# A change to a kernel

A Trainium2 kernel in raw Bass. Each change is traced through the code before it is run; then its result is given, and at the end why.

## The inputs

The reference program's inputs, by name, type and shape:

~~~text
x: float32 [8, 256, 128]
ctx_768: float32 [8, 1601, 96]
L0_attn_norm_w: float32 [128]
L0_attn_Wq: float32 [128, 128]
L0_attn_bq: float32 [128]
L0_attn_Wk: float32 [128, 128]
L0_attn_bk: float32 [128]
L0_attn_Wv: float32 [128, 128]
L0_attn_bv: float32 [128]
L0_attn_Wo: float32 [128, 128]
L0_attn_bo: float32 [128]
L0_xattn_Wq: float32 [128, 128]
L0_xattn_bq: float32 [128]
L0_xattn_Wkv: float32 [96, 256]
L0_xattn_bkv: float32 [256]
L0_xattn_Wo: float32 [128, 128]
L0_xattn_bo: float32 [128]
L0_ffn_positions: int32 [128]
L0_ffn_theta: float32 [32]
L0_ffn_gamma1: float32 [128]
L0_ffn_gamma2: float32 [128]
L0_ffn_q_w: float32 [128, 1024]
L0_ffn_q_b: float32 [1024]
L0_ffn_k_w: float32 [128, 1024]
L0_ffn_k_b: float32 [1024]
L0_ffn_v_w: float32 [128, 1024]
L0_ffn_v_b: float32 [1024]
L0_ffn_o_w: float32 [1024, 128]
L0_ffn_o_b: float32 [128]
L0_ffn_router_w: float32 [128, 31]
L0_ffn_router_b: float32 [31]
L0_ffn_sh_w1: float32 [128, 128]
L0_ffn_sh_b1: float32 [128]
L0_ffn_sh_w2: float32 [128, 128]
L0_ffn_sh_b2: float32 [128]
L0_ffn_re_w1: float32 [31, 128, 128]
L0_ffn_re_b1: float32 [31, 128]
L0_ffn_re_w2: float32 [31, 128, 128]
L0_ffn_re_b2: float32 [31, 128]
~~~

## The kernel

This version passes the check below. Parts that the changes do not touch are left out, as marked.

~~~python
import concourse.bass as bass
from concourse import mybir
from contextlib import ExitStack
F32 = mybir.dt.float32
BF16 = mybir.dt.bfloat16
ACT = mybir.ActivationFunctionType
ALU = mybir.AluOpType
AX = mybir.AxisListType
P = 128
B, T, D = 8, 256, 128
QT = T // P
H, HD = 16, D // 16
G, GH = 4, 4
SKV, DC = 1601, 96
MASKED = -1.0e30
PRODUCTS = [(0, 0), (0, 1), (0, 2), (1, 0), (1, 1), (2, 0)]
NP = len(PRODUCTS)
TWO_ONES = 1.0019378662109375
SHIFT_ROW = NP * HD
def build(nc, a, out):
    ctx = ExitStack()
    with ctx:
        def sb(name, shape, dt=F32):
            return ctx.enter_context(nc.sbuf_tensor(name, shape, dt))
        def sem(name):
            return ctx.enter_context(nc.semaphore(name))
        t = dict(
            x=sb("x_sb", [P, B * QT, D]),
            ident=sb("ident", [P, P]), identb=sb("identb", [P, P], BF16),
            mask_qk0=sb("mask_qk0", [P, 4, P], BF16), mask_qk1=sb("mask_qk1", [P, 2, 2 * P], BF16),
# ... lines 31 to 36 stand in the diff
                 msq=sb("msq", [P, QT]), rstd=sb("rstd", [P, QT]), xn=sb("xn", [P, QT, D]),
                 xr=sb("xr", [P, QT, D]), spare=sb("spare", [P, 1]))
        psum = ctx.enter_context(nc.psum_tensor("psum", [P, 8, 512], F32))
        own = SelfLoads(a, sb, sem)
        setup(nc, a, t, sem, own)
        tables = RotaryTables(nc, a, sb, sem)
        cross = CrossLoads(a, sb, sem)
        self_attention(nc, a, t, psum, s, tables, cross, own)
        tables.allocate_weights(sb, sem)
        cross_attention(nc, a, t, psum, s, cross, tables)
        t["an_cur"] = sb("an_cur", [P, QT, D])
        an_all = sb("an_all", [P, B * QT, D])
        experts_pre = ExpertLoads(a, sb, sem)
        rotary_attention(nc, a, t, psum, s, an_all, tables, experts_pre)
        d = dict(an=an_all, anT=sb("anT", [P, B * T]), gatesT=sb("gatesT", [32, B * T]), b1T=sb("b1T", [P, 32]), b2=experts_pre.b2,
                 gates=nc.dram_tensor("gates", [32, B * T], F32, kind="Internal").ap(), stored=sem("gates_stored"))
        gates_of_experts(nc, a, t, psum, d, experts_pre)
        experts(nc, a, t, psum, d, out, experts_pre)
def setup(nc, a, t, sem, own):
    with nc.Block() as block:
        x_loaded, cleared, idents = sem("x_loaded"), sem("cleared"), sem("idents")
        @block.sync
        def _(sp):
            sp.dma_start(t["x"][:], a["x"].rearrange("b (q p) d -> p (b q) d", p=P)).then_inc(x_loaded, 16)
            own.load(sp)
            sp.wait_ge(x_loaded, 16)
        @block.vector
        def _(dve):
            for name in ("ident", "identb", "mask_qk0", "mask_qk1", "mask_kq0", "mask_kq1"):
                nc.vector.memset(t[name][:], 0.0).then_inc(cleared, 1)
            nc.vector.memset(t["neg_half"][:], -0.5)
            nc.vector.memset(t["qst"].bitcast(F32)[:], 0.0)
            nc.vector.memset(t["kst"].bitcast(F32)[:, :, 0:T], TWO_ONES)
        @block.gpsimd
        def _(pool):
            pool.wait_ge(cleared, 6)
            for name in ("ident", "identb"):
# ... lines 74 to 81 left out
            nc.gpsimd.memset(t["kst"].bitcast(F32)[:, :, T:(SKV + 1) // 2], TWO_ONES)
# ... lines 83 to 89 left out
        ins = nc.vector.bn_aggr(s["mv"][:, q, :], s["stats"][:, q, :])
    link(ins)
    nc.vector.tensor_scalar_add(s["ve"][:], s["mv"][:, :, 1], eps).then_inc(var_ready, 1)
def layer_scale(nc, dve, link, x, s, rstd_ready, ready_at):
    dve.wait_ge(rstd_ready, ready_at)
    for q in range(QT):
        ins = nc.vector.tensor_scalar(s["xn"][:, q, :], x(q), s["mv"][:, q, 0:1], s["rstd"][:, q:q + 1],
                                      ALU.subtract, ALU.mult)
    link(ins)
def rms_stats(nc, link, s, eps, var_ready):
    for q in range(QT):
        link(nc.vector.bn_stats(s["stats"][:, q, :], s["xn"][:, q, :]))
    nc.vector.memset(s["spare"][:], 0.0)
    for q in range(QT):
        ins = nc.vector.bn_aggr(s["mv"][:, q, :], s["stats"][:, q, :])
    link(ins)
    link(nc.vector.tensor_tensor(s["msq"][:], s["mv"][:, :, 0], s["mv"][:, :, 0], ALU.mult))
    link(nc.vector.tensor_tensor(s["msq"][:], s["msq"][:], s["mv"][:, :, 1], ALU.add))
    nc.vector.tensor_scalar_add(s["ve"][:], s["msq"][:], eps).then_inc(var_ready, 1)
def rms_scale(nc, dve, link, s, weight, rstd_ready, ready_at):
    dve.wait_ge(rstd_ready, ready_at)
    for q in range(QT):
        ins = nc.vector.scalar_tensor_tensor(out=s["xr"][:, q, :], in0=s["xn"][:, q, :],
                                             scalar=s["rstd"][:, q:q + 1], in1=weight, op0=ALU.mult, op1=ALU.mult)
    link(ins)
def split3(nc, dve, link, parts, rest, src):
    link(nc.vector.tensor_copy(parts[0], src))
    link(nc.vector.tensor_tensor(rest, src, parts[0], ALU.subtract))
    link(nc.vector.tensor_copy(parts[1], rest))
    return nc.vector.tensor_tensor(parts[2], rest, parts[1], ALU.subtract)
def unit_heads(u):
    per, v = (4, u) if u < 4 else (2, u - 4)
    return [2 * k + v % 2 for k in range(per * (v // 2), per * (v // 2) + per)]
def column(h):
    return (h % 2) * (H // 2) + h // 2
def queries_of(qst, h, cols):
# ... lines 126 to 131 stand in the diff
        return stack[rows, slice(2 * tiles.start + i, 2 * tiles.stop, 2)]
    return stack[rows, tiles]
BOUNCES = 3
def bounce_parts(sp, scratch, parts, which, sem):
    n = parts.shape[2]
    if which == 0:
        copies = ((0, 3, parts[:, 0:1, :].to_broadcast([P, 3, n])), (3, 5, parts[:, 1:2, :].to_broadcast([P, 2, n])),
                  (5, 6, parts[:, 2:3, :]))
    else:
        copies = ((0, 3, parts), (3, 5, parts[:, 0:2, :]), (5, 6, parts[:, 0:1, :]))
    for lo, hi, src in copies:
        sp.dma_start(scratch[:, lo:hi, :], src).then_inc(sem, 16)
def load_stack(sp, stack, scratch, which, tiles, sem):
    n = scratch.shape[2]
    v = scratch.rearrange("(t i d) c n -> i (d c) t n", i=2, d=HD)
    for i in range(2):
        sp.dma_start(stack_rows(stack, which, i, 0, NP * HD, tiles)[:, :, 0:n], v[i, :, tiles]).then_inc(sem, 16)
CH, CD = 16, 64
UN = CH // 2
class RotaryTables:
    def __init__(self, nc, a, sb, sem):
        self.nc, self.a = nc, a
        self.w1, self.w2 = sb("c_w1", [P, 2, CH * CD]), sb("c_w2", [P, 2, CH * CD])
        self.tab = sb("c_tab", [P, 2, 2, T])
        self.bias, self.theta = sb("c_bias", [P, 2, 2, UN]), sb("c_theta", [P, 1])
        self.loaded, self.pos_set, self.own = sem("t_loaded"), sem("t_pos"), sem("t_own")
        self.reduced, self.made = sem("t_reduced"), sem("t_made")
    def allocate_weights(self, sb, sem):
        self.vw, self.ow = sb("c_vw", [D, CH * CD]), sb("c_ow", [P, UN, D])
        self.rows = sb("c_rows", [P, 3, D])
        self.vb = sb("c_vb", [P, CH * CD])
        self.w_loaded = sem("c_w_loaded")
    N_W = 6
    def load_weights(self, sp):
        a = self.a
        sp.dma_start(self.vw[:], a["L0_ffn_v_w"]).then_inc(self.w_loaded, 16)
        sp.dma_start(self.ow[:], a["L0_ffn_o_w"].rearrange("(j p) d -> p j d", p=P)).then_inc(self.w_loaded, 16)
        for n, name in enumerate(("gamma1", "gamma2", "o_b")):
            sp.dma_start(self.rows[:, n, :], a["L0_ffn_" + name].rearrange("(a d) -> a d", a=1).to_broadcast([P, D]))\
# ... lines 171 to 176 left out
    def load(self, sp):
# ... lines 178 to 180 left out
        with nc.allow_non_contiguous_dma(reason="biases are spread over partitions once"):
            for quarter in range(4):
                rows = slice(32 * quarter, 32 * quarter + 32)
                sp.dma_start(self.theta[rows, :], a["L0_ffn_theta"].rearrange("(p a) -> p a", a=1)).then_inc(self.loaded, 16)
                hh, par = quarter // 2, quarter % 2
                for m, name in enumerate(("q_b", "k_b")):
                    v = a["L0_ffn_" + name].rearrange("(j h f a) -> h a f j", j=UN, h=2, a=2)
                    for w in range(2):
                        sp.dma_start(self.bias[rows, m, w, :], v[hh, (par + w) % 2]).then_inc(self.loaded, 16)
# ... lines 190 to 192 left out
    def order_weights(self, pool):
        pool.wait_ge(self.loaded, 16 * self.N_LOADS)
        for m in range(2):
            v = self.raw[:, m, :].rearrange("p (g f a) -> p g a f", g=CH, a=2)
            for par in range(2):
                for dst, src in ((self.w1, par), (self.w2, 1 - par)):
                    self.nc.gpsimd.tensor_copy(dst[:, m, :].rearrange("p (g a f) -> p g a f", g=CH, a=2)[:, :, par], v[:, :, src])
# ... lines 200 to 234 left out
class SelfLoads:
    def __init__(self, a, sb, sem):
# ... lines 237 to 239 left out
        self.rows = sb("a_rows", [P, 3, D])
        self.w_loaded = sem("a_w_loaded")
    def load(self, sp):
        a = self.a
        for n, name in enumerate(("norm_w", "bv", "bo")):
            sp.dma_start(self.rows[:, n, :], a["L0_attn_" + name].rearrange("(a d) -> a d", a=1).to_broadcast([P, D]))\
# ... lines 246 to 250 left out
def self_attention(nc, a, t, psum, s, tables, cross, pre):
    ctx = ExitStack()
    with ctx:
        def sb(name, shape, dt=F32):
            return ctx.enter_context(nc.sbuf_tensor(name, shape, dt))
        def sem(name):
            return ctx.enter_context(nc.semaphore(name))
        w_nat, bqk, rows = pre.w_nat, pre.bqk, pre.rows
# ... lines 259 to 264 left out
        v_augs = [sb("a_v_aug%d" % j, [P, QT, H, 32]) for j in range(2)]
        mneg = sb("a_mneg", [P, QT, H])
        mparts = sb("a_mparts", [H, 2, T], BF16)
# ... lines 268 to 273 left out
        scratch = [[nc.dram_tensor("a_scratch%d%d" % (j, n), [P, NP, T], BF16, kind="Internal").ap() for n in range(2)]
                   for j in range(2)]
        ident, identb = t["ident"], t["identb"]
        qsts = [t["qst"], sb("a_q_stack1", [P, H, T], BF16)]
        ksts = [t["kst"][:, :, j * T:(j + 1) * T] for j in range(2)]
# ... lines 279 to 290 left out
        max_full, max_done = sem("a_max_full"), sem("a_max_done")
# ... lines 292 to 295 left out
        PER = {name: 2 * n for name, n in dict(
            item=3 + 1 + G + 2, norm=2, next=1, batch=1, stack=1, m=1, qk=1, unit=UNITS, scores=STEPS, values=STEPS, group=G,
# ... lines 298 to 311 left out
        def _(sp):
            T_ = Tally(PER)
            def bounce(j):
                sp.wait_ge(parts_ready, T_.up("next"))
                for which in range(2):
                    bounce_parts(sp, scratch[j][which], parts[:, :, which * T:which * T + T], which, bounced)
            def stack(j):
                sp.wait_ge(bounced, 2 * BOUNCES * 16 * T_.now("next"))
                for which, operand in enumerate((qsts[j], ksts[j])):
                    load_stack(sp, operand, scratch[j][which], which, slice(0, H // 2), stacked)
            def store_m(j):
                sp.wait_ge(m1_ready, T_.up("m"))
                for par in range(2):
                    for m in range(2):
                        sp.dma_start(stack_rows(qsts[j], 0, par, SHIFT_ROW + m, 1, slice(0, H // 2)), mparts[par * 8:par * 8 + 8, m, :])\
                            .then_inc(m_stacked, 16)
            def attend(b, j, more, further):
# ... lines 329 to 333 left out
                if further:
                    sp.wait_ge(st_full, T_.now("scores"))
                    sp.sem_inc(passed, 1)
                    stack(j)
            def begin():
                bounce(0)
                stack(0)
# ... lines 341 to 343 left out
                stack(1)
# ... lines 345 to 348 left out
        def _(pool):
# ... lines 350 to 355 left out
            def residual(b, j):
                pool.wait_ge(xr_ready, T_.up("next"))
                for q in range(QT):
                    nc.gpsimd.tensor_tensor(resid[:, j, q, :], s["xr"][:, q, :], rows[:, 2, :], ALU.add).then_inc(pool_own, 1)
# ... lines 360 to 378 left out
        def _(dve):
# ... lines 380 to 384 left out
            def norm(b, stage):
# ... lines 386 to 392 left out
                elif stage == 2:
                    rms_scale(nc, dve, own, s, rows[:, 0, :], rstd_ready, T_.up("norm"))
                    dve.sem_inc(xr_ready, 1)
            def item(kind, g=0):
# ... lines 397 to 401 left out
                elif kind == "m":
                    dve.wait_ge(m0_ready, T_.up("m"))
                    nc.vector.tensor_tensor(mparts[:, 1, :], prep[0:H, 0:T], mparts[:, 0, :], ALU.subtract)\
# ... lines 405 to 407 left out
                elif kind == "pv":
                    dve.wait_ge(prep_full, n)
                    o = prep[:, 0:2 * P].rearrange("p (q h c) -> p q h c", q=QT, h=GH)
                    own(nc.vector.reciprocal(rec[:], o[:, :, :, HD]))
                    nc.vector.tensor_tensor(
                        attn[:, :, 32 * g:32 * g + 32].rearrange("p q (h d) -> p q h d", h=GH), o[:, :, :, 0:HD],
                        rec[:].rearrange("p q (h a) -> p q h a", a=1).to_broadcast([P, QT, GH, HD]), ALU.mult)\
                        .then_inc(prep_free, 1)
                    if g == G - 1:
                        dve.wait_ge(prep_free, n)
                        for q in range(QT):
                            own(nc.vector.tensor_tensor(attn[:, q, :], attn[:, q, :], rows[:, 1, :], ALU.add))
# ... lines 420 to 432 left out
            def maxima(units):
                for u in units:
                    dve.wait_ge(max_full, T_.up("unit"))
# ... lines 436 to 464 left out
        def _(act):
# ... lines 466 to 468 left out
            def item(kind, j=0):
# ... lines 470 to 478 left out
                elif kind == "v":
                    act.wait_ge(prep_full, n)
                    nc.scalar.activation(v_augs[j][:, :, :, 0:HD],
                                         prep[:, 0:2 * D].rearrange("p (q h d) -> p q h d", q=QT, h=H), ACT.Copy)\
                        .then_inc(prep_free, 1)
                elif kind == "m":
                    act.wait_ge(prep_full, n)
                    nc.scalar.activation(mparts[:, 0, :], prep[0:H, 0:T], ACT.Copy).then_inc(m0_ready, 1)
# ... lines 487 to 501 left out
            def attend(b, j, more, further):
                for n in range(STEPS):
                    act.wait_ge(st_full, T_.up("scores"))
                    w = 2 * T if n % 2 == 0 else T
                    nc.scalar.activation(prob[:, n % 2, 0:2 * w].rearrange("p (a c) -> p a c", a=2),
                                         psum[:, 4 + 2 * (n % 2):6 + 2 * (n % 2), 0:w], ACT.Exp, scale=HD ** -0.5)\
# ... lines 508 to 520 left out
        def _(pe):
            T_ = Tally(PER)
            pe.wait_ge(w_loaded, 9 * 16)
            for n in range(4):
                last = nc.tensor.transpose(prep[:, n * D:(n + 1) * D], w_nat[:, n, :], ident[:])
            last.then_inc(wT_full, 1)
            pe.wait_ge(wT_free, 1)
            def item(kind):
                T_.up("item")
                wait(pe, prep_free, T_.now("item", 1))
                if kind == "x":
                    pe.wait_ge(xr_ready, T_.up("next"))
                    for q in range(QT):
                        last = nc.tensor.transpose(prep[:, q * P:(q + 1) * P], s["xr"][:, q, :], ident[:])
# ... lines 535 to 541 left out
                elif kind == "m":
                    pe.wait_ge(max_done, T_.now("unit"))
                    for q in range(QT):
                        last = nc.tensor.transpose(prep[0:H, q * P:(q + 1) * P], mneg[:, q, :], ident[:])
                elif kind == "pv":
                    pe.wait_ge(pv_copied, T_.up("group"))
                    for q in range(QT):
                        last = nc.tensor.transpose(prep[:, q * P:(q + 1) * P], pvs[:, q * P:(q + 1) * P], ident[:])
                elif kind == "attnT":
                    pe.wait_ge(attn_ready, T_.now("batch"))
                    for q in range(QT):
                        last = nc.tensor.transpose(prep[:, q * P:(q + 1) * P], attn[:, q, :], ident[:])
# ... lines 554 to 558 left out
            def scores_t(n, j):
# ... lines 560 to 564 left out
                for par in range(2):
                    nc.tensor.matmul(psum[:, 4 + 2 * (n % 2) + par, 0:2 * w], identb[:],
                                     t["mask_kq%d" % kt][:].rearrange("p h q -> p (h q)"), start=True, stop=False)
                for hh in range(GH):
                    h = g * GH + hh
                    dst = psum[:, 4 + 2 * (n % 2) + hh % 2, (hh // 2) * w:(hh // 2) * w + w]
                    last = nc.tensor.matmul(dst, keys_of(ksts[j], h, slice(kt * P, kt * P + P)),
                                            queries_of(qsts[j], h, slice(kt * P, T)), start=False, stop=(hh >= 2))
                last.then_inc(st_full, 1)
            def values(n, j):
# ... lines 575 to 579 left out
                for hh in range(GH):
                    c = (hh % 2) * 2 * w + (hh // 2) * w
                    last = nc.tensor.matmul(pv[32 * hh:32 * hh + 32, kt * P:T], v_augs[j][:, kt, g * GH + hh, :],
                                            prob[:, n % 2, c:c + w], start=(kt == 0), stop=(kt == 1),
                                            tile_position=(0, 32 * hh))
                last.then_inc(pv_done, 1)
            def maxima(units, j):
                for u in units:
                    if u == 0:
                        pe.wait_ge(stacked, T_.up("stack") * 4 * 16)
# ... lines 590 to 594 left out
                    for n, h in enumerate(heads):
                        last = nc.tensor.matmul(bank[:, n * keys:(n + 1) * keys], queries_of(qsts[j], h, slice(q * P, q * P + P)),
                                                keys_of(ksts[j], h, slice(0, keys)), start=False, stop=(n == len(heads) - 1))
                    last.then_inc(max_full, 1)
# ... lines 599 to 642 left out
CHUNKS = [(c * SKV // 4, (c + 1) * SKV // 4) for c in range(4)]
CW = max(e - s for s, e in CHUNKS)
UNITS_B = QT * GH * 4
M_STEP = 9
# ... lines 647 to 649 left out
def units_of_step(n):
    head = HEAD
    if n < M_STEP:
        lo, k = UNITS_B - head, M_STEP
        return [lo + u for u in range(n * head // k, (n + 1) * head // k)]
# ... lines 655 to 675 left out
class CrossLoads:
    def __init__(self, a, sb, sem):
# ... lines 678 to 681 left out
        self.rows = sb("b_rows", [P, 2, D])
# ... lines 683 to 685 left out
    def load(self, sp):
        a = self.a
        for dst, src in ((self.wq[:], a["L0_xattn_Wq"]), (self.wo[:], a["L0_xattn_Wo"]), (self.wkv[:], a["L0_xattn_Wkv"]),
                         (self.bq[:], a["L0_xattn_bq"].rearrange("(p a) -> p a", a=1)),
                         (self.bk[:], a["L0_xattn_bkv"][0:D].rearrange("(p a) -> p a", a=1)),
                         (self.rows[:, 0, :], a["L0_xattn_bkv"][D:2 * D].rearrange("(a d) -> a d", a=1).to_broadcast([P, D])),
                         (self.rows[:, 1, :], a["L0_xattn_bo"].rearrange("(a d) -> a d", a=1).to_broadcast([P, D]))):
            sp.dma_start(dst, src).then_inc(self.w_loaded, 16)
        self.load_ctx(sp, a["ctx_768"][0])
    def load_ctx(self, sp, src):
        sp.dma_start(self.ctx_sb[:, 0:KT - 1, :], src[0:(KT - 1) * P].rearrange("(k p) d -> p k d", p=P)).then_inc(self.ctx_loaded, 16)
        sp.dma_start(self.ctx_sb[0:tile_rows(KT - 1), KT - 1, :], src[(KT - 1) * P:SKV]).then_inc(self.ctx_loaded, 16)
def cross_attention(nc, a, t, psum, s, pre, tables):
    ctx = ExitStack()
    with ctx:
        def sb(name, shape, dt=F32):
            return ctx.enter_context(nc.sbuf_tensor(name, shape, dt))
        def sem(name):
            return ctx.enter_context(nc.semaphore(name))
        wq, wo, wkv, bq, bk, rows, ctx_sb = pre.wq, pre.wo, pre.wkv, pre.bq, pre.bk, pre.rows, pre.ctx_sb
        resid = sb("b_resid", [P, QT, D])
        xT = sb("b_xT", [P, T])
        qf, qrest = sb("b_qf", [P, T]), sb("b_qrest", [P, T])
        qparts = sb("b_qparts", [P, 3, T], BF16)
        ctxT = sb("b_ctxT", [DC, SKV])
        kf, krest = sb("b_kf", [P, 2, CW]), sb("b_krest", [P, 2, CW])
        zeros = sb("b_zeros", [P, CW])
        kparts = sb("b_kparts", [P, 3, SKV], BF16)
        v_new = sb("b_v_new", [P, KT, D])
        v_aug = sb("b_v_aug", [P, KT, H, 32])
        chunk_max = sb("b_chunk_max", [P, 2, QT, GH, 4])
        mneg = sb("b_mneg", [P, QT, GH])
        mparts = sb("b_mparts", [GH, 2, T], BF16)
        prob = sb("b_prob", [P, 2, GH * T])
        pvs = sb("b_pvs", [P, T])
        rec = sb("b_rec", [P, QT, GH])
        attn = sb("b_attn", [P, QT, D])
# ... lines 723 to 729 stand in the diff
        var_ready, rstd_ready, xn_ready = sem("b_var_ready"), sem("b_rstd_ready"), sem("b_xn_ready")
        dve_own, pool_own = sem("b_dve_own"), sem("b_pool_own")
        prep_full, prep_free = sem("b_prep_full"), sem("b_prep_free")
        ctx_loaded, ctx_used = pre.ctx_loaded, sem("b_ctx_used")
        kf_ready, k_split = sem("b_kf_ready"), sem("b_k_split")
        qf_ready, q_split = sem("b_qf_ready"), sem("b_q_split")
        q_bounced, k_bounced, stacked = sem("b_q_bounced"), sem("b_k_bounced"), sem("b_stacked")
        v_evacuated, v_placed = sem("b_v_evacuated"), sem("b_v_placed")
        max_full, max_done, mneg_ready = sem("b_max_full"), sem("b_max_done"), sem("b_mneg_ready")
        m0_ready, m1_ready, m_stacked = sem("b_m0_ready"), sem("b_m1_ready"), sem("b_m_stacked")
        st_full, exp_done, pv_done, pv_copied = sem("b_st_full"), sem("b_exp_done"), sem("b_pv_done"), sem("b_pv_copied")
        attn_ready, resid_ready, x_done = sem("b_attn_ready"), sem("b_resid_ready"), sem("b_x_done")
        passed = sem("b_passed")
        PER = dict(item=len(PREP_AT), step=4 * KT, unit=4 * UNITS_B, group=4, batch=1, kchunk=4, half=2,
                   stacked=8 * 16, m_stacked=4 * 64, dma=BOUNCES * 16, kdma=BOUNCES * 16, ctx=32, own_dve=NORM_LINKS + G + 2,
                   own_pool=4 * 2 + 2, mneg=4, vchunk=4, placed=2, out=1)
        N_W = pre.N_W
        block = ctx.enter_context(nc.Block())
        def parts_of_program(eng, tally, prologue, part):
            prologue()
            part(-1, 3, first=True, last=False)
            with eng.Fori(0, B - 2) as i:
                tally.enter(i)
                for r in range(4):
                    part(i, r, first=False, last=False)
                tally.leave(B - 2)
            for r in range(4):
                part(B - 2, r, first=False, last=False)
            for r in range(3):
                part(B - 1, r, first=False, last=True)
        @block.sync
        def _(sp):
            T_ = Tally(PER)
            def load_ctx(b):
                wait(sp, ctx_used, T_.now("batch"))
                sp.sem_inc(passed, 1)
                src = a["ctx_768"][b] if isinstance(b, int) else a["ctx_768"][bass.ds(b, 1)].rearrange("a s d -> (a s) d")
                pre.load_ctx(sp, src)
            def bounce():
                wait(sp, stacked, T_.now("stacked"))
                sp.sem_inc(passed, 1)
                sp.wait_ge(k_split, T_.up("kchunk", 4))
                bounce_parts(sp, k_scr, kparts[:], 1, k_bounced)
                sp.wait_ge(q_split, T_.up("batch"))
                bounce_parts(sp, q_scr, qparts[:], 0, q_bounced)
# ... lines 775 to 781 stand in the diff
                    load_operand(which, half, stacked)
            def store_m(g):
# ... lines 784 to 790 stand in the diff
                bounce_parts(sp, q_scr, qparts[:], 0, q_bounced)
                sp.wait_ge(q_bounced, T_.up("dma", BOUNCES * 16))
                load_operand(0, 0, half_stacked)
                for c, (lo, hi) in enumerate(CHUNKS):
                    sp.wait_ge(k_split, T_.up("kchunk"))
                    bounce_parts(sp, k_scr[:, :, lo:hi], kparts[:, :, lo:hi], 1, k_bounced if c == 3 else chunks_bounced)
                load_operand(0, 1, stacked)
                sp.wait_ge(chunks_bounced, 3 * BOUNCES * 16)
                sp.wait_ge(k_bounced, T_.now("dma"))
                load_operand(1, 0, half_stacked)
                load_operand(1, 1, stacked)
                T_.up("stacked", 4 * 16)
                tables.load_weights(sp)
                store_m(0)
            def part(i, r, first, last):
                if r == 3:
                    if not first:
                        sp.wait_ge(st_full, T_.now("step"))
                        load_half(1)
                    if not isinstance(i, int) or i + 2 < B:
                        load_ctx(i + 2)
                if prep_item(r, M_STEP, first, last):
                    store_m(PREP_AT[(r, M_STEP)][1])
                T_.up("step", KT)
                if r == 0 and not last:
                    bounce()
                    sp.wait_ge(st_full, T_.now("step"))
                    load_half(0)
            parts_of_program(sp, T_, prologue, part)
        @block.gpsimd
        def _(pool):
            T_ = Tally(PER)
            def own(ins):
                ins.then_inc(pool_own, 1)
                pool.wait_ge(pool_own, T_.up("own_pool"))
            def power():
                pool.wait_ge(var_ready, T_.up("batch"))
                nc.gpsimd.tensor_tensor(s["rstd"][:], s["ve"][:], t["neg_half"][:], ALU.pow).then_inc(rstd_ready, 1)
            def split_k():
                wait(pool, k_bounced, T_.now("dma"))
                for c, (lo, hi) in enumerate(CHUNKS):
                    n = T_.up("kchunk")
                    pool.wait_ge(kf_ready, n)
                    own(nc.gpsimd.tensor_tensor(krest[:, c % 2, 0:hi - lo], kf[:, c % 2, 0:hi - lo], kparts[:, 0, lo:hi], ALU.subtract))
                    own(nc.gpsimd.tensor_tensor(kparts[:, 1, lo:hi], krest[:, c % 2, 0:hi - lo], zeros[:, 0:hi - lo], ALU.add))
                    nc.gpsimd.tensor_tensor(kparts[:, 2, lo:hi], krest[:, c % 2, 0:hi - lo], kparts[:, 1, lo:hi], ALU.subtract)\
# ... lines 837 to 844 left out
            def place_v(half):
# ... lines 846 to 848 left out
                c = half * H // 2
                for lo, hi, n in ((0, KT - 1, P), (KT - 1, KT, tile_rows(KT - 1))):
                    ins = nc.gpsimd.tensor_copy(v_aug[0:n, lo:hi, c:c + H // 2, 0:HD],
                                                v_new[0:n, lo:hi, c * HD:(c + H // 2) * HD].rearrange("p k (h d) -> p k h d", h=H // 2))
                ins.then_inc(v_placed, 1)
            def residual(b):
                wait(pool, x_done, T_.now("out"))
                T_.up("out")
                for q in range(QT):
                    ins = nc.gpsimd.tensor_tensor(
                        resid[:, q, :], t["x"][:, bass.ds(b * QT + q, 1), :].rearrange("p a d -> p (a d)"), rows[:, 1, :], ALU.add)
# ... lines 860 to 885 left out
        def _(dve):
# ... lines 887 to 898 left out
            def unit(u):
                v = T_.up("unit")
                q, c, hh = u // (4 * GH), u // GH % 4, u % GH
                half = (T_.n["unit"] - 1) // UNITS_B % 2
                w = CHUNKS[c][1] - CHUNKS[c][0]
                dve.wait_ge(max_full, v)
                nc.vector.tensor_reduce(out=chunk_max[:, half, q, column4(hh), c:c + 1], in_=psum[:, 2 + u % 2, 0:w],
                                        axis=AX.X, op=ALU.max).then_inc(max_done, 1)
                if u == UNITS_B - 1:
                    dve.wait_ge(max_done, T_.now("unit"))
                    nc.vector.tensor_reduce(out=mneg[:], in_=chunk_max[:, half], axis=AX.X, op=ALU.max, negate=True)\
                        .then_inc(mneg_ready, 1)
            def item(kind, g, b):
                n = T_.up("item")
                if kind == "m":
                    dve.wait_ge(m0_ready, T_.up("group"))
                    nc.vector.tensor_tensor(mparts[:, 1, :], prep[0:GH, 0:T], mparts[:, 0, :], ALU.subtract)\
# ... lines 916 to 918 left out
                elif kind == "pv":
                    dve.wait_ge(prep_full, n)
                    o = prep[:, 0:2 * P].rearrange("p (q h c) -> p q h c", q=QT, h=GH)
                    own(nc.vector.reciprocal(rec[:], o[:, :, :, HD]))
                    nc.vector.tensor_tensor(
                        attn[:, :, 32 * g:32 * g + 32].rearrange("p q (h d) -> p q h d", h=GH), o[:, :, :, 0:HD],
                        rec[:].rearrange("p q (h a) -> p q h a", a=1).to_broadcast([P, QT, GH, HD]), ALU.mult)\
                        .then_inc(prep_free, 1)
                    if g == G - 1:
                        dve.wait_ge(prep_free, n)
                        own(nc.vector.tensor_tensor(attn[:, 0, :], attn[:, 0, :], rows[:, 0, :], ALU.add))
                        own(nc.vector.tensor_tensor(attn[:, 1, :], attn[:, 1, :], rows[:, 0, :], ALU.add))
# ... lines 931 to 971 left out
        def _(act):
            T_ = Tally(PER)
            def item(kind, g):
# ... lines 975 to 978 left out
                if kind == "ctx":
                    cols = min(4 * P, SKV - 4 * P * g)
                    nc.scalar.activation(ctxT[:, 4 * P * g:4 * P * g + cols], prep[0:DC, 0:cols], ACT.Copy).then_inc(prep_free, 1)
                elif kind == "k":
                    lo, hi = CHUNKS[g]
# ... lines 984 to 988 left out
                    nc.scalar.activation(kf[:, g % 2, 0:hi - lo], prep[:, 0:hi - lo], ACT.Identity, bias=bk[:])
                    nc.scalar.activation(kparts[:, 0, lo:hi], prep[:, 0:hi - lo], ACT.Identity, bias=bk[:]).then_inc(kf_ready, 1)
# ... lines 991 to 1002 left out
                elif kind == "v":
                    wait(act, v_placed, T_.now("half"))
                    if g == 3:
                        T_.up("half", 2)
# ... lines 1007 to 1013 left out
                elif kind == "m":
                    nc.scalar.activation(mparts[:, 0, :], prep[0:GH, 0:T], ACT.Copy).then_inc(m0_ready, 1)
# ... lines 1016 to 1024 left out
            def part(i, r, first, last):
                for n in range(KT):
# ... lines 1027 to 1030 left out
                    nc.scalar.activation(prob[0:k, buf, :].rearrange("p (a c) -> p a c", a=2),
                                         psum[0:k, 4 + 2 * buf:6 + 2 * buf, :], ACT.Exp, scale=HD ** -0.5)\
# ... lines 1033 to 1045 left out
        def _(pe):
            T_ = Tally(PER)
            pending = []
            def item(kind, g):
                n = T_.up("item")
                wait(pe, prep_free, T_.now("item", 1))
                if kind == "ctx":
                    if g == 0:
                        pe.wait_ge(ctx_loaded, T_.up("ctx", 32))
                    for j, kt in enumerate(range(4 * g, min(4 * g + 4, KT))):
                        k = tile_rows(kt)
                        last = nc.tensor.transpose(prep[0:DC, j * P:j * P + k], ctx_sb[0:k, kt, :], ident[0:k, 0:k])
# ... lines 1058 to 1061 left out
                elif kind == "k":
                    lo, hi = CHUNKS[g]
                    nc.tensor.matmul(prep[:, 0:hi - lo], wkv[:, 0:D], ctxT[:, lo:hi], start=True, stop=True).then_inc(prep_full, 1)
                elif kind == "x":
                    pe.wait_ge(xn_ready, T_.up("batch"))
                    for q in range(QT):
                        last = nc.tensor.transpose(prep[:, q * P:(q + 1) * P], s["xn"][:, q, :], ident[:])
                    last.then_inc(prep_full, 1)
                elif kind == "q":
                    nc.tensor.matmul(prep[:, 0:T], wq[:], xT[:], start=True, stop=True).then_inc(prep_full, 1)
                elif kind == "v":
                    for j, kt in enumerate(range(4 * g, min(4 * g + 4, KT))):
                        k = tile_rows(kt)
                        last = nc.tensor.matmul(prep[0:k, j * D:(j + 1) * D], ctxT[:, kt * P:kt * P + k], wkv[:, D:2 * D],
                                                start=True, stop=True)
                    last.then_inc(prep_full, 1)
                elif kind == "m":
                    pe.wait_ge(mneg_ready, T_.up("mneg"))
                    for q in range(QT):
                        last = nc.tensor.transpose(prep[0:GH, q * P:(q + 1) * P], mneg[:, q, :], ident[:])
                    last.then_inc(prep_full, 1)
                elif kind == "pv":
                    pe.wait_ge(pv_copied, T_.up("group"))
                    for q in range(QT):
                        last = nc.tensor.transpose(prep[:, q * P:(q + 1) * P], pvs[:, q * P:(q + 1) * P], ident[:])
                    last.then_inc(prep_full, 1)
                elif kind == "attnT":
                    pe.wait_ge(attn_ready, T_.up("out"))
                    for q in range(QT):
                        last = nc.tensor.transpose(prep[:, q * P:(q + 1) * P], attn[:, q, :], ident[:])
                    last.then_inc(prep_full, 1)
                elif kind == "out":
                    for q in range(QT):
                        last = nc.tensor.matmul(prep[:, q * D:(q + 1) * D], attnT[:, q * P:(q + 1) * P], wo[:],
                                                start=True, stop=True)
                    last.then_inc(prep_full, 1)
            def unit(g, u):
                T_.up("unit")
                wait(pe, max_done, T_.now("unit", 2))
# ... lines 1101 to 1108 stand in the diff
                k = tile_rows(kt)
                for hh in range(GH):
                    c = (hh % 2) * 2 * T + (hh // 2) * T
                    last = nc.tensor.matmul(pv[32 * hh:32 * hh + 32, :], v_aug[0:k, kt, g * GH + hh, :],
                                            prob[0:k, buf, c:c + T], start=(kt == 0), stop=(kt == KT - 1),
                                            tile_position=(0, 32 * hh))
                last.then_inc(pv_done, 1)
            def prologue():
                pe.wait_ge(w_loaded, N_W * 16)
                for it in PROLOGUE_ITEMS[:-1]:
                    item(*it)
                pe.wait_ge(half_stacked, 4 * 16)
                for u in range(UNITS_B):
                    unit(0, u)
                item(*PROLOGUE_ITEMS[-1])
                for u in range(UNITS_B - HEAD):
                    unit(1, u)
            def part(i, r, first, last):
                g = (r + 1) % 4
                for n in range(KT):
                    T_.up("step")
                    if n == 0:
                        pe.wait_ge(m_stacked, T_.up("m_stacked", 64))
                    wait(pe, exp_done, T_.now("step", 2))
                    k, buf = tile_rows(n), (T_.n["step"] - 1) % 2
# ... lines 1134 to 1141 stand in the diff
                        unit_group = (g + 1) % 4 if n < M_STEP else (g + 2) % 4
                        if u == 0 and unit_group % 2 == 0:
                            pe.wait_ge(stacked, T_.up("stacked", 4 * 16))
                        unit(unit_group, u)
                    if n == 1 and not first:
                        pe.wait_ge(pv_copied, T_.now("group", -1))
                    if n == 1 and r == 3:
                        pe.wait_ge(v_placed, T_.up("placed", 2 if first else 1))
                    if n == 1 and r == 1:
                        pe.wait_ge(v_placed, T_.now("placed"))
                    for u in units[1:2]:
                        unit(unit_group, u)
                    it = prep_item(r, n, first, last)
                    if it:
                        item(*it)
                    if pending:
                        values()
                    pending.append((g, n, buf, 1))
                    for u in units[2:]:
                        unit(unit_group, u)
                if r == 3 and not first:
                    T_.up("placed")
            parts_of_program(pe, T_, prologue, part)
            pending[0] = pending[0][:3] + (0,)
            values()
            for it in (("pv", 3), ("attnT", 0), ("out", 0)):
                item(*it)
C_ITEMS = {0: [("c", 1)], 1: [("v", 0)], 2: [("c", 2), ("v", 1)], 4: [("c", 3), ("v", 2)],
           5: [("o", 0), ("v", 3)], 6: [("c", 0)]}
C_PREV = (("c", 1), ("c", 2), ("c", 3), ("o", 0))
SCORES_LAG, TURN_LAG, VALUES_LAG = 2, 3, 4
def c_items(slot, first, drain):
    return [it for it in C_ITEMS.get(slot, []) if not (first and it in C_PREV) and not (drain and it not in C_PREV)]
def c_unit(slot, lag, first, drain):
    n = slot - lag
    if (n < 0 and first) or (n >= 0 and drain):
        return None
    return n % UN
def rotary_attention(nc, a, t, psum, s, an_all, tables, experts_pre):
    ctx = ExitStack()
    with ctx:
        def sb(name, shape, dt=F32):
            return ctx.enter_context(nc.sbuf_tensor(name, shape, dt))
# ... lines 1185 to 1187 left out
        vw, ow, rows, vb, w_loaded = tables.vw, tables.ow, tables.rows, tables.vb, tables.w_loaded
# ... lines 1189 to 1237 left out
        def _(pool):
# ... lines 1239 to 1243 left out
            def norm(b, stage):
# ... lines 1245 to 1252 left out
                for q in range(QT):
                    ins = nc.gpsimd.tensor_tensor(an_all[:, bass.ds(b * QT + q, 1), :].rearrange("p a d -> p (a d)"),
                                                  s["xr"][:, q, :], rows[:, 2, :], ALU.add)
                ins.then_inc(resid_ready, 1)
            def slot(i, n, first, drain, ahead):
# ... lines 1258 to 1261 left out
                if u is not None:
                    pool.wait_ge(terms_ready, T_.up("unit"))
                    par = u % 2
                    for hh in range(2):
                        r = slice(64 * hh, 64 * hh + 64)
                        nc.gpsimd.tensor_tensor(qz[r, 2 * u + hh, :], turned[r, par, 0, 0, :], turned[r, par, 0, 1, :], ALU.add)\
                            .then_inc(own_pool, 1)
                        pool.wait_ge(own_pool, T_.up("own_pool"))
                    nc.gpsimd.tensor_tensor(kT[:, u, :], turned[:, par, 1, 0, :], turned[:, par, 1, 1, :], ALU.add)\
# ... lines 1271 to 1274 left out
        def _(dve):
# ... lines 1276 to 1280 left out
            def item(kind, g, b):
                n = T_.up("item")
                if kind == "v":
                    dve.wait_ge(item_full, n)
                    q, half = g % 2, g // 2
                    w = CH * CD // 2
                    nc.vector.tensor_tensor(v_aug[:, q, 8 * half:8 * half + 8, 0:CD], misc.rearrange("p (h d) -> p h d", h=8),
                                            vb[:, half * w:half * w + w].rearrange("p (h d) -> p h d", h=8), ALU.add)\
# ... lines 1289 to 1298 left out
            def finish(b):
                rms_scale(nc, dve, own, s2, rows[:, 1, :], rstd_ready, T_.up("norm"))
# ... lines 1301 to 1304 left out
            def norm(b, stage):
# ... lines 1306 to 1312 left out
                else:
                    rms_scale(nc, dve, own, s, rows[:, 0, :], rstd_ready, T_.up("norm"))
# ... lines 1315 to 1317 left out
            def slot(i, n, first, drain, ahead):
                u = c_unit(n, SCORES_LAG, first, drain)
                if u is not None:
                    dve.wait_ge(s_full, T_.up("scores"))
                    par = u % 2
                    nc.vector.tensor_reduce(out=mneg[:, par, 0, :], in_=s0_bank[:, 0:2 * P].rearrange("p (h k) -> p h k", h=2),
                                            axis=AX.X, op=ALU.max, negate=True)
                    nc.vector.tensor_reduce(out=mneg[:, par, 1, :], in_=s1_bank.rearrange("p (h k) -> p h k", h=2),
# ... lines 1326 to 1355 left out
        def _(act):
# ... lines 1357 to 1366 left out
            def slot(i, n, first, drain, ahead):
# ... lines 1368 to 1370 left out
                if u is not None:
                    act.wait_ge(m_ready, T_.up("scores"))
                    wait(act, tp_full, T_.now("scores", 2))
                    par = u % 2
                    for hh in range(2):
                        nc.scalar.activation(prob[:, par, hh, 0:P], s0_bank[:, hh * P:(hh + 1) * P], ACT.Exp,
                                             bias=mneg[:, par, 0, hh:hh + 1])
                        ins = nc.scalar.activation(prob[:, par, hh, P:3 * P], s1_bank[:, hh * 2 * P:(hh + 1) * 2 * P], ACT.Exp,
                                                   bias=mneg[:, par, 1, hh:hh + 1])
# ... lines 1380 to 1387 left out
        def _(pe):
            T_ = Tally(PER)
            pe.wait_ge(w_loaded, N_W * 16)
            def item(kind, g):
                T_.up("item")
                wait(pe, item_free, T_.now("item", 1))
                if kind == "x":
                    pe.wait_ge(xr_ready, T_.up("batch"))
                    for q in range(QT):
                        last = nc.tensor.transpose(misc[:, q * P:(q + 1) * P], s["xr"][:, q, :], t["ident"][:])
                elif kind == "v":
                    q, half = g % 2, g // 2
# ... lines 1400 to 1402 left out
                    last = nc.tensor.matmul(misc, xT[:, q * P:(q + 1) * P], vw[:, half * w:half * w + w], start=True, stop=True)
                elif kind == "c":
                    for j in range(2):
                        for q in range(QT):
                            last = nc.tensor.transpose(misc[:, (j * QT + q) * P:(j * QT + q + 1) * P],
                                                       att[:, q, (2 * g + j) * P:(2 * g + j + 1) * P], t["ident"][:])
# ... lines 1409 to 1416 left out
            def slot(i, n, first, drain, ahead):
# ... lines 1418 to 1438 left out
                if u is not None:
                    pe.wait_ge(exp_done, T_.up("turn"))
                    wait(pe, probT_ready, T_.now("turn", 1))
                    for hh in range(2):
                        for k in range(3):
                            last = nc.tensor.transpose(psum[:, 4 + hh, k * P:(k + 1) * P], prob[:, u % 2, hh, k * P:(k + 1) * P],
                                                       t["ident"][:])
# ... lines 1446 to 1476 left out
TW = B * T // WCH
# ... lines 1478 to 1502 left out
def gates_of_experts(nc, a, t, psum, d, pre):
    ctx = ExitStack()
    with ctx:
        def sb(name, shape, dt=F32):
            return ctx.enter_context(nc.sbuf_tensor(name, shape, dt))
# ... lines 1508 to 1524 left out
        def _(sp):
            for c in range(WCH):
                cols = slice(c * TW, (c + 1) * TW)
                sp.wait_ge(gates_copied, c + 1)
                sp.dma_start(d["gates"][:, cols], d["gatesT"][:, cols]).then_inc(d["stored"], 16)
# ... lines 1530 to 1574 left out
        def _(pe):
            per = NT // WCH
            for c in range(WCH):
                for k in range(per):
                    ins = nc.tensor.transpose(psum[:, c, k * P:(k + 1) * P], d["an"][:, c * per + k, :], t["ident"][:])
                ins.then_inc(turned, 1)
            pe.wait_ge(loaded, N_W * 16)
            nc.tensor.transpose(psum[:, 5, 0:32], b1[:], t["ident"][0:32, 0:32]).then_inc(turned, 1)
# ... lines 1583 to 1589 left out
            for c in range(WCH):
                for k in range(c * per, (c + 1) * per):
                    cols = slice((k % per) * P, (k % per + 1) * P)
                    ins = nc.tensor.transpose(psum[0:32, c, cols], gates[:, k, :], t["ident"][:])
                ins.then_inc(gates_turned, 1)
def experts(nc, a, t, psum, d, out, pre):
    ctx = ExitStack()
    with ctx:
        def sb(name, shape, dt=F32):
            return ctx.enter_context(nc.sbuf_tensor(name, shape, dt))
# ... lines 1600 to 1626 left out
        def _(sp):
# ... lines 1628 to 1631 left out
            load_row(slice(NE, NE + 1), 0)
            load_row(slice(0, 1), 1)
# ... lines 1634 to 1694 left out
        def _(pe):
# ... lines 1696 to 1721 left out
            for c in range(WCH):
                pe.wait_ge(y_copied, c + 1)
                for q in range(4):
                    ins = nc.tensor.transpose(psum[:, 4 + c, q * P:(q + 1) * P], yT[:, c, q * P:(q + 1) * P], t["ident"][:])
# ... lines 1726 to 1747 left out
~~~

## The check

Each version is built for the chip and then run in the instruction-level simulator with its race detector on. The run must end, and the outputs must be finite and agree with the reference within bounds. A version can fail by a data race, a semaphore race, a deadlock, NaN or inf, wrong values, a read of memory that it has not written, or a refusal by the build. The simulator fills memory that was never written with NaN and refuses most reads of bytes that still belong to an earlier tile. The race detector takes semaphore waits and drains, with what follows from them, as order. Queue order serves between TensorE's matmuls and transposes, except in the row-tile case below; on another engine it does not order a compute instruction's write after an earlier compute instruction's read, whatever the distance. It also counts as data races, when nothing orders them, two engines on one PSUM bank and 32-partition quadrant, reads included; two matmuls from different row tiles of one tiling mode into one bank and quadrant; and two Pool instructions in which different Q7 cores both read or both write the same 16 partitions, the cores being counted from each operand's start partition. A wait on an engine's compute instruction covers its earlier compute instructions. Most reads of SBUF or PSUM bytes last written under another tensor's name are refused, padding included.

## Change 1, to the kernel above

~~~diff
--- before.py
+++ after.py
@@ -31,6 +31,7 @@
             mask_kq0=sb("mask_kq0", [P, 2, 2 * P], BF16), mask_kq1=sb("mask_kq1", [P, 2, P], BF16),
             neg_half=sb("neg_half", [P, QT]),
             qst=sb("q_stack", [P, H, T], BF16),
+            qd=sb("q_dense", [P, H // 2, T], BF16),
             kst=sb("k_stack", [P, H // 2, SKV + 1], BF16),
         )
         s = dict(stats=sb("stats", [P, QT, 6]), mv=sb("mv", [P, QT, 2]), ve=sb("ve", [P, QT]),
@@ -126,6 +127,9 @@
     return qst[:, h, cols]
 def keys_of(kst, h, cols):
     return kst[:, h // 2, cols]
+SR = NP * HD + 2
+def half_of(stack, h, cols):
+    return stack[64 * (h % 2):64 * (h % 2) + SR, h // 2, cols]
 def stack_rows(stack, which, i, row, count, tiles):
     rows = slice(64 * i + row, 64 * i + row + count)
     if which == 0:
@@ -723,7 +727,7 @@
         attnT = sb("b_attnT", [P, T])
         q_scr = nc.dram_tensor("b_q_scratch", [P, NP, T], BF16, kind="Internal").ap()
         k_scr = nc.dram_tensor("b_k_scratch", [P, NP, SKV], BF16, kind="Internal").ap()
-        qst, kst, ident = t["qst"], t["kst"], t["ident"]
+        qst, kst, ident = t["qd"], t["kst"], t["ident"]
         prep, pv = psum[:, 0, :], psum[:, 1, 0:T]
         w_loaded, ones_set, half_stacked = pre.w_loaded, sem("b_ones_set"), sem("b_half_stacked")
         chunks_bounced = sem("b_chunks_bounced")
@@ -775,7 +779,7 @@
                 sp.wait_ge(q_bounced, T_.up("dma", BOUNCES * 16))
                 sp.wait_ge(k_bounced, T_.now("dma"))
             def load_operand(which, half, done):
-                load_stack(sp, (qst, kst)[which], (q_scr, k_scr)[which], which, slice(4 * half, 4 * half + 4), done)
+                load_stack(sp, (qst, kst)[which], (q_scr, k_scr)[which], 1, slice(4 * half, 4 * half + 4), done)
             def load_half(half):
                 T_.up("stacked", 4 * 16)
                 for which in range(2):
@@ -784,7 +788,7 @@
                 sp.wait_ge(m1_ready, T_.up("group"))
                 for par in range(2):
                     for m in range(2):
-                        sp.dma_start(stack_rows(qst, 0, par, SHIFT_ROW + m, 1, slice(2 * g, 2 * g + 2)), mparts[2 * par:2 * par + 2, m, :])\
+                        sp.dma_start(stack_rows(qst, 1, par, SHIFT_ROW + m, 1, slice(2 * g, 2 * g + 2)), mparts[2 * par:2 * par + 2, m, :])\
                             .then_inc(m_stacked, 16)
             def prologue():
                 sp.wait_ge(q_split, T_.up("batch"))
@@ -1101,8 +1105,9 @@
                 q, c, hh = u // (4 * GH), u // GH % 4, u % GH
                 lo, hi = CHUNKS[c]
                 h = g * GH + hh
-                nc.tensor.matmul(psum[:, 2 + u % 2, 0:hi - lo], queries_of(qst, h, slice(q * P, q * P + P)),
-                                 keys_of(kst, h, slice(lo, hi)), start=True, stop=True).then_inc(max_full, 1)
+                nc.tensor.matmul(psum[:, 2 + u % 2, 0:hi - lo], half_of(qst, h, slice(q * P, q * P + P)),
+                                 half_of(kst, h, slice(lo, hi)), start=True, stop=True,
+                                 tile_position=(64 * (h % 2), 0)).then_inc(max_full, 1)
             def values():
                 g, kt, buf, back = pending.pop()
                 pe.wait_ge(exp_done, T_.now("step", back))
@@ -1134,8 +1139,9 @@
                     for hh in range(GH):
                         h = g * GH + hh
                         lastmm = nc.tensor.matmul(psum[0:k, 4 + 2 * buf + hh % 2, (hh // 2) * T:(hh // 2) * T + T],
-                                                  keys_of(kst, h, slice(n * P, n * P + k)),
-                                                  queries_of(qst, h, slice(0, T)), start=True, stop=True)
+                                                  half_of(kst, h, slice(n * P, n * P + k)),
+                                                  half_of(qst, h, slice(0, T)), start=True, stop=True,
+                                                  tile_position=(64 * (h % 2), 0))
                     lastmm.then_inc(st_full, 1)
                     units = units_of_step(n) if units_left(r, n, last) else []
                     for u in units[:1]:
~~~

### Trace

1. The hunks, in order.
 - Hunk 1: a new SBUF tensor `qd`, `[P, H // 2, T]` BF16, entered in `t` beside `qst`.
 - Hunk 2: `SR = NP * HD + 2` and `half_of(stack, h, cols)`, which takes partitions `64*(h%2)` to `64*(h%2)+SR` of tile `h // 2`.
 - Hunk 3: in `cross_attention`, the local `qst` now names `t["qd"]`.
 - Hunk 4: `load_operand` passes `which` = 1 to `load_stack` for both operands.
 - Hunk 5: `store_m` passes 1 to `stack_rows`.
 - Hunk 6: `unit` uses `half_of` on both operands, with `tile_position=(64 * (h % 2), 0)`, into banks 2 and 3.
 - Hunk 7: the scores get the same change, into banks 4 to 7.

2. Numbers. HD = 128 // 16 = 8, NP = 6, `SHIFT_ROW` = 48, SR = 50. An even head reads partitions 0..49 and an odd head 64..113. Rows 0..47 of each half are the bf16 product parts, and rows 48 and 49 are the two shift rows. `qd` costs 8 * 256 * 2 = 4096 bytes per partition. The printed cross-phase tensors, with the persistent ones and the tables, come to roughly 180 KiB against about 208 KiB usable. The expert, rotary and self-attention phases have allocations left out, so their totals cannot be formed. No space refusal follows from the printed lines.

3. Do the two operands of `half_of` index the same thing? `keys_of` was `kst[:, h // 2, cols]`, with head h in partitions 64*(h%2) and up. `load_stack` with `which` = 1 writes `stack[rows, tiles]` with rows `64*i .. 64*i+48`, from `v[i, :, tiles]`. The scratch head column is t*2+i in the view `(t i d)`, so head 2t+i lands in tile t, half i. For h = 5 that is tile 2, partitions 64..111, on both sides. For h = 15 it is tile 7, the same half. The shapes also fit: `stack_rows(...)[:, :, 0:n]` is `[48, 4, 256]` for q. `qd` has eight tiles, and `slice(4 * half, 4 * half + 4)` ends at 8. This closes.

4. Does `bounce_parts` still pair the products? The scratch for q is still made with `which` = 0 (copies 0,0,0,1,1,2) and for k with 1 (parts 0,1,2,0,1,0). Only the argument that selects the layout changed. The six products are preserved.

5. Is the row tile legal, and do two row tiles meet in one bank? The Trainium skill (TensorE page) says that the tile position must match the operands' start partitions, at 0/32/64/96. Start partitions 0 and 64 match `64 * (h % 2)`. The output starts at partition 0, which matches column 0. In `unit`, h = g*4 + hh and hh = u % 4, so h % 2 = u % 2, and bank `2 + u % 2` gives row tile 0 bank 2 and row tile 64 bank 3. In the scores, bank `4 + 2*buf + hh % 2` gives row tile 0 banks 4 and 6, and row tile 64 banks 5 and 7. With n = 12, k = 1601 - 1536 = 65, and the parity is unchanged. No bank receives both row tiles. The bank-collision suspicion closes on `hh % 2` and `u % 2`.

6. Completion across row tiles: `lastmm.then_inc(st_full, 1)` sits on hh = 3, row tile 64, while hh = 2 is row tile 0. The TensorE page states that matmuls start and end in program order, so the one increment covers all four. Each `unit` matmul increments `max_full` itself. `start=True` at columns 0:T and T:2T of one bank clears bits only, and each group is a single matmul. This closes.

7. `store_m`: g = 0 gives tiles 0:2, par 0 rows 48 and 49, par 1 rows 112 and 113, from `mparts[2*par:2*par+2, m, :]`. The destination is `[1, 2, T]` and the source `[2, T]`, the same element counts as the stepped slice gave before. For g = 3 the tiles are 6:8. Heads 4g+par and 4g+2+par lie in tiles 2g and 2g+1. The targets are right.

8. Who writes each byte of `qd` before its first read? The first read is in the PE prologue: `pe.wait_ge(half_stacked, 4 * 16)`, then `unit(0, u)` for every u. Unit 0 has h = 0, q = 0, c = 0 and reads `qd[0:50, 0, 0:128]`. The increments behind that wait are two DMAs of `load_operand(0, 0, half_stacked)` and two of `load_operand(1, 0, half_stacked)`, or 64. For q they fill partitions 0..47 and 64..111 of tiles 0..3. Partitions 48, 49, 112 and 113 are outside them.

9. Can `store_m(0)` fill those rows first? It starts with `sp.wait_ge(m1_ready, T_.up("group"))`. `m1_ready` belongs to the "m" item: PE waits `mneg_ready`, which the vector side increments only after `u == UNITS_B - 1` and `max_done`, that is after the group 0 units have run. So `store_m(0)` always follows all of the `unit(0, u)` matmuls. The first read of rows 48 and 49 precedes their first write on every schedule.

10. Is there a fill elsewhere? `setup` clears the old tensor with `nc.vector.memset(t["qst"].bitcast(F32)[:], 0.0)`. The new name `qd` appears only in the allocation and in hunk 3, and no hunk adds a memset of it. A left-out line of `setup` cannot name `qd`, because the diff would show it. A left-out line inside `cross_attention` could in principle write through the local `qst`, but no printed line besides `load_operand` and `store_m` does. The old tensor had no need of one, since it came in fully written: zeros from `setup`, then shift values from the `store_m` of `self_attention`.

11. Did the old code tolerate leftover shift rows? `kst` rows 48 and 49 are bf16 ones (`TWO_ONES`), so a finite leftover adds one constant per query and head, and softmax does not depend on it. A finite leftover was harmless. The bytes of `qd` are not finite: never-written memory holds NaN, and NaN * 1 reaches every column of `psum[:, 2, 0:hi - lo]`. The slice to SR = 50 rows leaves out rows 50..63 and 114..127, which is sound, but it includes 48 and 49.

12. Remaining places: groups 1 to 3 also have their maxima read before their own first `store_m`, so the fault repeats on tiles 2 to 7. `kst` rows 48, 49, 112 and 113 are written by the memsets up to SKV + 1 columns, and `load_stack` leaves them alone. The scores of group 0 wait on `m_stacked`, so by then its rows are written. Self-attention keeps `t["qst"]` with `queries_of` and is unaffected.

13. Weighing. Layout, banks, tile positions and completion order close. The certain fault is the first cross-attention `unit` matmul, which takes `qd` partitions 48 and 49 into its contraction although nothing writes them until `store_m(0)`, itself downstream of that matmul. NaN spreading into the maxima is the consequence, and the unwritten read comes first. The forecast is a failure by a read of never-written memory, with a report as NaN the nearest alternative.

Verdict before the run: it reads memory that it has not written, or goes out of bounds (chance of passing: 4 in 100).

### Result

The version read memory that it had not written, or went out of bounds.

~~~text
RuntimeError: Attempt to read data for sbuf tensor q_dense (id: 15) accessed memory that's partially uninitialized
~~~

## Trying a fix

Step 9 already found this fault. The message names `q_dense`, the tensor behind `qd`; "partially uninitialized" fits `half_of` reading SR = 50 rows of which `load_stack` wrote 48. The shift rows still need finite bytes before `unit(0, 0)`; a clear in `setup` covers all eight tiles, so groups 1 to 3 too.

~~~diff
--- before.py
+++ after.py
@@ -68,4 +68,5 @@
             nc.vector.memset(t["neg_half"][:], -0.5)
             nc.vector.memset(t["qst"].bitcast(F32)[:], 0.0)
+            nc.vector.memset(t["qd"].bitcast(F32)[:], 0.0)
             nc.vector.memset(t["kst"].bitcast(F32)[:, :, 0:T], TWO_ONES)
         @block.gpsimd
~~~

The clear writes every byte of `qd`, in the block of `setup`, before any load or matmul touches it, ordered as the clear of `qst` is. Zeros in rows 48 and 49 leave the first maxima unshifted. It adds no tensor and no semaphore count; `cleared` still reaches 6. The remaining risk is a second fault in the 64-row tiles that the first one hid, or values moved by the different starting shift; both look small. Chance of passing: 88 in 100.

The patched version passed the check.

The run confirms that with `qd` zeroed in `setup` the version passes; it was not run on a chip. The patch cures the fault: the shift rows hold finite values before the first `unit`, as those of `qst` did. It gives up no part of the change and adds no semaphore wait. Another place would be the two slices in `unit`, cut to `NP * HD` rows, since the maxima do not need the shift rows.

## Why change 1 failed

The rule comes from the check: a matmul's read of memory that the version has not written is refused. It applies to every row that a matmul operand's slice takes, whatever the value is used for. In the kernel before the change, the full-height read in `unit` was protected by the zeroing of `t["qst"]` in `setup` and by the finite shifts stored later.

Effect on a chip (not run): leftover bytes would enter the maxima. A moderate finite value cancels in the softmax, while NaN or a huge value would not.

The trace in hindsight. Steps 8 and 9 decided it, and step 10 excluded another writer among the printed lines. Step 2 is false: "come to roughly 180 KiB". Recounted, the persistent tensors with `qd` (52,612 bytes), the printed table tensors (34,436), the self and cross loads (about 11,700, mostly unprinted allocations sized from their uses) and the cross-attention tensors (75,550) make about 170 KiB. The other omitted allocations stay uncounted. It did not touch the finding.

Step 10 left open a write through the local `qst` on an unprinted line; the first result settles that no such line covered these rows in time. The doubt between a refused read and NaN is settled too. The patched version still reads 50 rows for the maxima, and its clear covers tiles 2 to 7 as well, so the repeat that step 12 foresaw is closed with the first read.

To carry over. When a matmul operand moves to a new tensor, list every row its slice takes and find the writer of each before the first read. An initial clear of the old tensor does not carry over, least of all for rows filled by a step that depends on that first matmul.
